# A change to a kernel

A Trainium2 kernel in raw Bass. Each change is traced through the code before it is run; then its result is given, and at the end why.

## The inputs

From the reference program:

~~~python
kernel_name = 'mk_adj_resnorm_d2_adj_r2_676e5a'
_drawn_inputs = setup_inputs
def setup_inputs(seed: int=0):
    np.random.seed(seed)
    _w = jnp.asarray
    def _rec_inputs():
        import jax
        import jax.numpy as jnp
        _gk = jax.random.key(seed)
        x = -0.0002928 + 1 * jax.random.normal(jax.random.fold_in(_gk, 1), (16, 512, 256), jnp.float32)
        _a = jax.random.bernoulli(jax.random.fold_in(_gk, 2), 0.015625, (512, 512))
        _a = jnp.logical_or(_a, jnp.swapaxes(_a, -1, -2))
        _a = jnp.logical_or(_a, jnp.eye(512, dtype=bool))
        adj = _a.astype(jnp.int32)
        return (x, adj)
    x, adj = _rec_inputs()
    def _L0_gnn_setup():
        import jax, jax.numpy as jnp
        import numpy as np
        D_MODEL = 256
        NUM_HEADS = 8
        D_HEAD = D_MODEL // NUM_HEADS
        B, N = (4, 1024)
        key = jax.random.key(seed)
        ks = jax.random.split(key, 10)
        s = 1.0 / np.sqrt(D_MODEL)
        inp = {'h': jax.random.normal(ks[0], (B, N, D_MODEL), dtype=jnp.float32), 'adj': jax.random.randint(ks[1], (N, N), 0, 2, dtype=jnp.int32), 'Wq': jax.random.uniform(ks[2], (D_MODEL, D_MODEL), jnp.float32, -s, s), 'bq': jax.random.uniform(ks[3], (D_MODEL,), jnp.float32, -s, s), 'Wk': jax.random.uniform(ks[4], (D_MODEL, D_MODEL), jnp.float32, -s, s), 'bk': jax.random.uniform(ks[5], (D_MODEL,), jnp.float32, -s, s), 'Wv': jax.random.uniform(ks[6], (D_MODEL, D_MODEL), jnp.float32, -s, s), 'bv': jax.random.uniform(ks[7], (D_MODEL,), jnp.float32, -s, s), 'Wo': jax.random.uniform(ks[8], (D_MODEL, D_MODEL), jnp.float32, -s, s), 'bo': jax.random.uniform(ks[9], (D_MODEL,), jnp.float32, -s, s)}
        return inp
    _L0_gnn_all = _L0_gnn_setup()
    _L0_gnn_in = {k: v for k, v in _L0_gnn_all.items() if k in ('Wq', 'bq', 'Wk', 'bk', 'Wv', 'bv', 'Wo', 'bo')}
    del _L0_gnn_all
    def _L1_gnn_setup():
        import jax, jax.numpy as jnp
        import numpy as np
        B, N, F, F1 = (512, 75, 256, 128)
        NEG = -1000000000.0
        ALPHA = 0.2
        key = jax.random.key(seed)
        k1, k2, k3, k4 = jax.random.split(key, 4)
        X = jax.random.normal(k1, (B, N, F), dtype=jnp.float32)
        A = jax.random.randint(k2, (N, N), 0, 2, dtype=jnp.int32)
        W = jax.random.normal(k3, (F, F1), dtype=jnp.float32) * (1.0 / np.sqrt(F))
        a = jax.random.normal(k4, (2, F1, 1), dtype=jnp.float32) * (1.0 / np.sqrt(F1))
        return {'X': X, 'A': A, 'W': W, 'a': a}
    _L1_gnn_all = _L1_gnn_setup()
    _L1_gnn_in = {k: v for k, v in _L1_gnn_all.items() if k in ('W', 'a')}
    del _L1_gnn_all
    return {'x': x, 'adj': adj, 'L0_gnn_Wq': _L0_gnn_in['Wq'], 'L0_gnn_bq': _L0_gnn_in['bq'], 'L0_gnn_Wk': _L0_gnn_in['Wk'], 'L0_gnn_bk': _L0_gnn_in['bk'], 'L0_gnn_Wv': _L0_gnn_in['Wv'], 'L0_gnn_bv': _L0_gnn_in['bv'], 'L0_gnn_Wo': _L0_gnn_in['Wo'], 'L0_gnn_bo': _L0_gnn_in['bo'], 'L1_gnn_W': _L1_gnn_in['W'], 'L1_gnn_a': _L1_gnn_in['a']}
def setup_inputs(seed=0):
    import zlib
    import numpy as np
    out = dict(_drawn_inputs(seed))
    spreads = {}
    factors = {'L0_gnn_bq': 32.228, 'L0_gnn_bk': 64.0}
    for name, (base, spread) in spreads.items():
        noise = np.random.default_rng([zlib.crc32(name.encode()), seed]).standard_normal(out[name].shape)
        drawn = base * np.exp(spread * noise) if base else spread * noise
        out[name] = jnp.asarray(drawn.astype(out[name].dtype))
    for name, factor in factors.items():
        out[name] = (out[name] * factor).astype(out[name].dtype)
    return out
~~~

## The kernel

This version passes the check below. Parts that the changes do not touch are left out, as marked.

~~~python
from contextlib import ExitStack
import concourse.bass as bass
from concourse import mybir
F32 = mybir.dt.float32
F32R = mybir.dt.float32r
I32 = mybir.dt.int32
ALU = mybir.AluOpType
ACT = mybir.ActivationFunctionType
P = 128
EPS = 1e-5
ALPHA = 0.2
NEG = -1e9
HUGE = 1e30
TOP = 3e38
def gat_kernel(nc, x, adj, Wq, bq, Wk, bk, Wv, bv, Wo, bo, W1, a1, out):
    B, N, D = x.shape
    H = 8
    DH = D // H
    SCALE = float(DH) ** -0.5
    T = N // P
    C = D // P
    O1 = W1.shape[1]
    HALF = N // 2
    U = 2 * H
    G = P // DH
    RING = 4
    LEAD = 3
    EXP_LEAD = 2
# ... lines 29 to 31 left out
    out_view = out.rearrange("b (t p) f -> b p t f", p=P)
    with ExitStack() as ctx:
        def sb(name, shape, dt=F32):
            return ctx.enter_context(nc.sbuf_tensor(name, shape, dt))
        def pb(name, shape):
            return ctx.enter_context(nc.psum_tensor(name, shape, F32))
        def sem(name):
            return ctx.enter_context(nc.semaphore(name))
        ident = sb("ident", [P, P])
        qkv_hi = sb("qkv_hi", [P, 3, C, D], F32R)
# ... lines 42 to 55 stand in the diff
        x_in = sb("x_in", [P, T, D])
        x_bo = sb("x_bo", [P, T, D])
        xt_hi = sb("xt_hi", [P, C, N], F32R)
        xt_lo = sb("xt_lo", [P, C, N], F32R)
        q_hi = sb("q_hi", [P, C, N], F32R)
        q_lo = sb("q_lo", [P, C, N], F32R)
        k_hi = sb("k_hi", [P, C, N], F32R)
        k_lo = sb("k_lo", [P, C, N], F32R)
# ... lines 64 to 68 left out
        row_min = sb("row_min", [P, RING, 2])
# ... lines 70 to 73 left out
        ot_hi = sb("ot_hi", [P, T, N], F32R)
        ot_lo = sb("ot_lo", [P, T, N], F32R)
        y = sb("y", [P, T, D])
        stats = sb("stats", [P, T, 6])
        moments = sb("moments", [P, T, 2])
        neg_mean = sb("neg_mean", [P, T])
        var_eps = sb("var_eps", [P, T])
# ... lines 81 to 93 stand in the diff
        z = sb("z", [P, T, D])
        stats2 = sb("stats2", [P, T, 6])
# ... lines 96 to 106 stand in the diff
        s_adj = sem("s_adj")
        ident_zero = sem("ident_zero")
        ident_done = sem("ident_done")
        v_zero = sem("v_zero")
        w_turned = sem("w_turned")
# ... lines 112 to 117 stand in the diff
        xt_hi_done = sem("xt_hi_done")
        xt_lo_done = sem("xt_lo_done")
# ... lines 120 to 141 left out
        moments_done = sem("moments_done")
        norm_small = sem("norm_small")
# ... lines 144 to 159 stand in the diff
        p1t_copied = sem("p1t_copied")
        pv1_done = sem("pv1_done")
        z_right_done = sem("z_right_done")
        z_left_done = sem("z_left_done")
# ... lines 164 to 166 left out
        z_normed = sem("z_normed")
        stored = sem("stored")
        dve_passed = sem("dve_passed")
        pool_passed = sem("pool_passed")
        def wait(eng, what, count):
            if not (isinstance(count, int) and count <= 0):
                eng.wait_ge(what, count)
        def wait_apart(eng, passed, what, count):
# ... lines 175 to 186 stand in the diff
            for m, w in enumerate((Wq, Wk, Wv)):
                sp.dma_start(w_in[:, m], w.rearrange("(c p) i -> p c i", p=P)).then_inc(s_const, 16)
            sp.dma_start(x_in[:, :, :], x_view[0]).then_inc(x_loaded, 16)
            wo_cols = wo_rows.rearrange("p c (g k d) -> p c g k d", k=2, d=DH)
            for copy in range(2):
                for c in range(C):
                    sp.dma_start(wo_cols[:, c, :, copy, :],
                                 Wo[c * P:(c + 1) * P, :].rearrange("p (g d) -> p g d", d=DH)
                                 ).then_inc(s_wo_rows, 16)
            sp.dma_start(adj_in, adj.rearrange("(t p) n -> p t n", p=P)).then_inc(s_adj, 16)
# ... lines 197 to 207 stand in the diff
                wait(sp, qk_hi_done, 4 * a + 4)
                wait(sp, qk_lo_done, 4 * a + 4)
                wait(sp, scores_done, 2 * (U * (a - 1) + H + G + g + 1))
                for dst, srcs in ((q_stack, (q_hi, q_hi, q_lo, q_lo)), (k_stack, (k_hi, k_lo, k_hi, k_lo))):
                    for r, src in enumerate(srcs):
                        sp.dma_start(dst[DH * r:DH * (r + 1), g:H:G, :].bitcast(F32), src[rows, :, :].bitcast(F32)
# ... lines 214 to 227 stand in the diff
            sp.wait_ge(stored, 16 * B)
# ... lines 229 to 235 stand in the diff
                        mm = nc.tensor.transpose(bank[:, c * D + o * P:c * D + (o + 1) * P],
                                                 w_in[:, m, o, c * P:(c + 1) * P], ident[:, :])
                mm.then_inc(w_turned, 1)
            pe.wait_ge(s_wo_rows, 16 * 4)
            for pair in range(T):
                for o in range(C):
                    mm = nc.tensor.transpose(wo_turned[:, pair, o * P:(o + 1) * P],
                                             wo_rows[:, o, pair * P:(pair + 1) * P], ident[:, :])
            mm.then_inc(w_turned, 1)
            pe.wait_ge(w_lo_done, 4)
            def x_transposed(a, c, bank):
                for t in range(T):
                    mm = nc.tensor.transpose(bank[:, t * P:(t + 1) * P], x_in[:, t, c * P:(c + 1) * P], ident[:, :])
                mm.then_inc(xt_done, 1)
# ... lines 250 to 253 left out
            def qk_tile(matrix, tile, bank):
                cols = slice(tile * P, (tile + 1) * P)
                for c in range(C):
                    mm = three_products(bank[:, :], qkv_hi[:, matrix, c, cols], qkv_lo[:, matrix, c, cols],
                                        xt_hi[:, c, :], xt_lo[:, c, :], c == 0, c == C - 1)
                mm.then_inc(qk_done, 1)
            def v_half(half, bank):
                for i in range(2):
                    rows = slice((2 * half + i) * P, (2 * half + i + 1) * P)
                    for c in range(C):
                        mm = three_products(bank[:, i * D:(i + 1) * D], xt_hi[:, c, rows], xt_lo[:, c, rows],
                                            qkv_hi[:, 2, c, :], qkv_lo[:, 2, c, :], c == 0, c == C - 1)
                mm.then_inc(v_done, 1)
# ... lines 267 to 274 left out
            def probs_transposed(g, u, s):
                wait(pe, normed, 2 * g + s + 1)
                wait(pe, pt_lo_done, 2 * (g - 1) + s + 1)
                for kt in range(T):
                    mm = nc.tensor.transpose(pt_bank[:, s, kt, :], probs[:, u % RING, s, kt * P:(kt + 1) * P],
                                             ident[:, :])
                mm.then_inc(turned, 1)
            def pv(g, u, b):
# ... lines 283 to 286 left out
                if head % 2 == 0:
                    wait(pe, ot_lo_done, (U * b + u) // 2 if isinstance(b, int) else b * (U // 2) + u // 2)
                for kt in range(T):
                    for part in (pt_hi, pt_lo):
                        mm = nc.tensor.matmul(o_bank[:, 0:HALF], v_cols[:, kt, head, :], part[:, u % 2, kt, :],
                                              start=(head % 2 == 0 and kt == 0 and part is pt_hi),
                                              stop=(head % 2 == 1 and kt == T - 1 and part is pt_lo))
                mm.then_inc(pv_done, 1)
            def out_projection(half, i):
                rows = slice((2 * half + i) * P, (2 * half + i + 1) * P)
                for pair in range(T):
                    mm = three_products(m0[:, i * D:(i + 1) * D], ot_hi[:, pair, rows], ot_lo[:, pair, rows],
                                        wo_hi[:, pair, :], wo_lo[:, pair, :], pair == 0, pair == T - 1)
                if i == 1:
                    mm.then_inc(wo_done, 1)
            def x1_transposed(half, bank):
                for c in range(C):
                    for i in range(2):
                        mm = nc.tensor.transpose(bank[:, (c * 2 + i) * P:(c * 2 + i + 1) * P],
                                                 x1[:, 2 * half + i, c * P:(c + 1) * P], ident[:, :])
                mm.then_inc(x1t_done, 1)
            def p1_transposed(t, bank):
                for kt in range(T):
                    mm = nc.tensor.transpose(bank[:, kt * P:(kt + 1) * P], edge[:, t, kt * P:(kt + 1) * P], ident[:, :])
                mm.then_inc(p1_turned, 1)
            def pv1(half, bank):
                for i in range(2):
                    for kt in range(T):
                        mm = nc.tensor.matmul(bank[:, i * P:(i + 1) * P], p1t[:, 2 * half + i, kt * P:(kt + 1) * P],
                                              h[:, kt, :], start=(kt == 0), stop=(kt == T - 1))
                mm.then_inc(pv1_done, 1)
            pe.wait_ge(x_loaded, 16)
            x_transposed(0, 0, m0)
            x_transposed(0, 1, m1)
            pe.wait_ge(xt_hi_done, 2)
            pe.wait_ge(xt_lo_done, 2)
            qk_tile(0, 0, m0)
            qk_tile(1, 0, m1)
            qk_tile(0, 1, m2)
            pe.wait_ge(qk_lo_done, 1)
            qk_tile(1, 1, m0)
            pe.wait_ge(qk_lo_done, 4)
            v_half(0, m0)
            pe.wait_ge(v_new_done, 1)
            v_half(1, m0)
# ... lines 332 to 349 stand in the diff
                            wait(pe, y_done, 2 * c + 1)
                            out_projection(1, 0)
                        if u == 2:
                            out_projection(1, 1)
                        if u == 3:
                            wait(pe, x1_done, 4 * c + 2)
                            wait(pe, z_left_done, 4 * c)
                            x1_transposed(0, m1)
                        if u == 4:
                            wait(pe, x1_done, 4 * c + 4)
                            x1_transposed(1, m2)
# ... lines 361 to 384 stand in the diff
                            qk_tile(0, 0, m0)
                        if u == 8:
                            qk_tile(1, 0, m1)
                        if u == 9:
                            if has_prev:
                                wait(pe, edges_done, 4 * c + 4)
                            qk_tile(0, 1, m2)
# ... lines 392 to 394 left out
                    if has_prev:
                        if u == 11:
                            wait(pe, p1_done, 4 * c + 2)
                            wait(pe, edges_done, 4 * c + 4)
# ... lines 399 to 402 left out
                        if u == 12:
                            wait(pe, p1_done, 4 * c + 4)
# ... lines 405 to 407 left out
                    if has_next:
                        if u == 11:
                            wait(pe, qk_lo_done, 4 * a + 4)
                            v_half(0, m0)
                        if u == 12:
                            wait(pe, v_new_done, 2 * a + 1)
                            v_half(1, m0)
                    if has_prev:
# ... lines 416 to 423 stand in the diff
                            if has_next:
                                wait(pe, v_new_done, 2 * a + 2)
# ... lines 426 to 431 stand in the diff
            act.wait_ge(w_turned, 4)
            for m, bank in enumerate((m0, m1, m2)):
                nc.scalar.activation(qkv_hi[:, m, :, :].rearrange("p c d -> p (c d)"), bank[:, :], ACT.Copy,
                                     scale=(-SCALE if m == 0 else 1.0)).then_inc(w_hi_done, 1)
            nc.scalar.copy(wo_hi[:, :, :], wo_turned).then_inc(w_hi_done, 1)
            def x_hi(a, c, bank):
                wait(act, xt_done, 2 * a + c + 1)
                wait(act, v_done, 2 * a)
                nc.scalar.copy(xt_hi[:, c, :], bank[:, :]).then_inc(xt_hi_done, 1)
# ... lines 441 to 447 left out
            def exponential(g, u, s):
                wait(act, masked, 2 * g + s + 1)
                p = probs[:, u % RING, s, :]
                nc.scalar.activation(p, p, ACT.Exp, bias=row_min[:, u % RING, s:s + 1], scale=-1.0,
                                     accum_out=den[:, u % RING, s:s + 1]).then_inc(exp_done, 1)
            def pt_high(g, u, s):
                wait(act, turned, 2 * g + s + 1)
                if s == 0:
                    wait(act, pv_done, g - 1)
                nc.scalar.copy(pt_hi[:, u % 2, :, s * P:(s + 1) * P], pt_bank[:, s, :, :]).then_inc(pt_hi_done, 1)
            def ot_high(b, pair_of_batch):
                half, pair = divmod(pair_of_batch, T)
                wait(act, pv_done, U * b + 2 * pair_of_batch + 2)
# ... lines 461 to 464 left out
            act.wait_ge(consts_done, 1)
            x_hi(0, 0, m0)
            x_hi(0, 1, m1)
            qk_hi(0, 0, q_hi, 0, bias_q, m0)
            qk_hi(0, 1, k_hi, 0, bias_k, m1)
            qk_hi(0, 2, q_hi, 1, bias_q, m2)
            qk_hi(0, 3, k_hi, 1, bias_k, m0)
# ... lines 472 to 491 stand in the diff
                            wait(act, x1t_done, 2 * c + half + 1)
# ... lines 493 to 516 stand in the diff
                            x_hi(a, 1, m1)
                        if u == 7:
                            qk_hi(a, 0, q_hi, 0, bias_q, m0)
                        if u == 8:
                            qk_hi(a, 1, k_hi, 0, bias_k, m1)
                        if u == 9:
                            qk_hi(a, 2, q_hi, 1, bias_q, m2)
                        if u == 10:
                            qk_hi(a, 3, k_hi, 1, bias_k, m0)
                    if has_prev and u in (11, 12):
                        for t, bank in (((0, m1), (1, m2)), ((2, m1), (3, m2)))[u - 11]:
                            wait(act, p1_turned, 4 * c + t + 1)
                            wait(act, pv1_done, 2 * c)
                            nc.scalar.copy(p1t[:, t, :], bank[:, :]).then_inc(p1t_copied, 1)
            batches(act, iteration)
        @block.vector
# ... lines 533 to 544 stand in the diff
                nc.vector.scalar_tensor_tensor(qkv_lo[:, m, :, :].rearrange("p c d -> p (c d)"), bank[:, :],
                                               (-SCALE if m == 0 else 1.0),
                                               qkv_hi[:, m, :, :].bitcast(F32).rearrange("p c d -> p (c d)"),
                                               ALU.mult, ALU.subtract).then_inc(w_lo_done, 1)
# ... lines 549 to 554 stand in the diff
                                        ).then_inc(xt_lo_done, 1)
            def qk_low(a, n, lo, hi, tile, bias, bank):
                wait(dve, qk_hi_done, 4 * a + n + 1)
                nc.vector.scalar_tensor_tensor(lo[:, tile, :], bank[:, :], bias[:, tile:tile + 1],
                                               hi[:, tile, :].bitcast(F32), ALU.add, ALU.subtract
                                               ).then_inc(qk_lo_done, 1)
            def v_add(a, half, bank):
                wait(dve, v_done, 2 * a + half + 1)
                wait(dve, v_cols_done, 4 * a)
                nc.vector.tensor_tensor(v_new[:, 2 * half:2 * half + 2, :],
                                        bank[:, :].rearrange("p (t d) -> p t d", t=2),
                                        bias_v[:, None, :].broadcast_to([P, 2, D]), ALU.add).then_inc(v_new_done, 1)
            def mask(g, u, s):
                wait(dve, turned, 2 * (g - RING) + s + 1)
                wait_apart(dve, dve_passed, scores_done, 2 * g + s + 1)
                nc.vector.tensor_tensor_reduce(probs[:, u % RING, s, :], s_bank[:, s, :],
                                               mask0[:, 2 * (u // H) + s, :], 1.0, TOP, ALU.add, ALU.min,
                                               row_min[:, u % RING, s:s + 1]).then_inc(masked, 1)
# ... lines 573 to 575 left out
            def pt_low(g, u, s):
                wait(dve, pt_hi_done, 2 * g + s + 1)
                cols = slice(s * P, (s + 1) * P)
                nc.vector.tensor_tensor(pt_lo[:, u % 2, :, cols], pt_bank[:, s, :, :],
                                        pt_hi[:, u % 2, :, cols].bitcast(F32), ALU.subtract).then_inc(pt_lo_done, 1)
            def ot_low(b, pair_of_batch):
                half, pair = divmod(pair_of_batch, T)
                wait(dve, ot_hi_done, 8 * b + pair_of_batch + 1)
                cols = slice(half * HALF, (half + 1) * HALF)
                nc.vector.tensor_tensor(ot_lo[:, pair, cols], o_bank[:, 0:HALF], ot_hi[:, pair, cols].bitcast(F32),
                                        ALU.subtract).then_inc(ot_lo_done, 1)
            def residual(b, half):
                wait(dve, wo_done, 2 * b + half + 1)
                wait(dve, x_bo_done, 2 * b + half + 1)
                wait(dve, x1_done, 4 * (b - 1) + 2 * half + 2)
# ... lines 591 to 613 stand in the diff
                wait(dve, z_right_done, c + 1)
                tiles = (2 * half, 2 * half + 1)
                for t in tiles:
                    nc.vector.scalar_tensor_tensor(z[:, t, 0:O1], bank[:, (t % 2) * P:(t % 2 + 1) * P],
                                                   rden1[:, t:t + 1], x1[:, t, 0:O1], ALU.mult, ALU.add
                                                   ).then_inc(z_left_done, 1)
                for t in tiles:
                    wait(dve, z_left_done, 4 * c + t + 1)
                    nc.vector.bn_stats(stats2[:, t, :], z[:, t, :]).then_inc(stats2_done, 1)
                for t in tiles:
                    wait_apart(dve, dve_passed, stats2_done, 4 * c + t + 1)
                    nc.vector.bn_aggr(moments2[:, t, :], stats2[:, t, :]).then_inc(moments2_done, 1)
# ... lines 626 to 628 left out
            qk_low(0, 1, k_lo, k_hi, 0, bias_k, m1)
            qk_low(0, 2, q_lo, q_hi, 1, bias_q, m2)
            qk_low(0, 3, k_lo, k_hi, 1, bias_k, m0)
            v_add(0, 0, m0)
            v_add(0, 1, m0)
            for g in range(LEAD):
                for s in range(2):
# ... lines 636 to 642 stand in the diff
                    if has_main and (u + NORM_LEAD < U or has_next):
                        reciprocal(g + NORM_LEAD, (u + NORM_LEAD) % U)
# ... lines 645 to 696 stand in the diff
            nc.gpsimd.memset(ident[:, :], 0.0).then_inc(ident_zero, 1)
            nc.gpsimd.memset(v_cols[:, :, :, :].bitcast(F32), 0.0).then_inc(v_zero, 1)
            pool.wait_ge(ident_zero, 1)
            nc.gpsimd.affine_select(out=ident[:, :], in_=ident[:, :], compare_op=ALU.not_equal, fill=1.0, base=0,
                                    pattern=[[-1, P]], channel_multiplier=1).then_inc(ident_done, 1)
            pool.wait_ge(v_zero, 1)
            def v_split(a, pair):
                wait(pool, v_new_done, 2 * a + 2)
                wait_apart(pool, pool_passed, pv_done, U * (a - 1) + H + 2 * pair + 2)
# ... lines 706 to 725 left out
            def inverse_deviation(moms, rows, small, before):
                nc.gpsimd.tensor_scalar(neg_mean[:, rows], moms[:, rows, 0], -1.0, 1.0, ALU.mult, ALU.mult
                                        ).then_inc(small, 1)
                nc.gpsimd.tensor_scalar(var_eps[:, rows], moms[:, rows, 1], EPS, 1.0, ALU.add, ALU.mult
                                        ).then_inc(small, 1)
                wait(pool, small, before + 2)
                nc.gpsimd.tensor_tensor(rstd[:, rows], var_eps[:, rows], neg_half[:, rows], ALU.pow
# ... lines 733 to 742 stand in the diff
                                            ALU.add, ALU.mult).then_inc(x1_done, 1)
            def second_norm(c, half):
                rows = slice(2 * half, 2 * half + 2)
                wait(pool, x1_done, 4 * c + 4)
                wait_apart(pool, pool_passed, moments2_done, 4 * c + 2 * half + 2)
                inverse_deviation(moments2, rows, norm2_small, 6 * c + 3 * half)
                wait_apart(pool, pool_passed, norm2_small, 6 * c + 3 * half + 3)
                for t in (2 * half, 2 * half + 1):
                    nc.gpsimd.tensor_scalar(z[:, t, :], z[:, t, :], neg_mean[:, t:t + 1], rstd[:, t:t + 1],
                                            ALU.add, ALU.mult).then_inc(z_normed, 1)
            def add_bo(b, half):
                rows = slice(2 * half, 2 * half + 2)
                wait(pool, x_loaded, 16 * (b + 1))
# ... lines 756 to 788 stand in the diff
                    if has_next:
                        if u == 13:
# ... lines 791 to 798 stand in the diff
_OUTS = [((16, 512, 256), 'float32')]
# ... lines 800 to 816 left out
~~~

## The check

Each version is built for the chip and then run in the instruction-level simulator with its race detector on. The run must end, and the outputs must be finite and agree with the reference within bounds. A version can fail by a data race, a semaphore race, a deadlock, NaN or inf, wrong values, a read of memory that it has not written, or a refusal by the build. The simulator fills memory that was never written with NaN and refuses most reads of bytes that still belong to an earlier tile.

## Change 1, to the kernel above

~~~diff
--- before.py
+++ after.py
@@ -42,14 +42,12 @@
         qkv_lo = sb("qkv_lo", [P, 3, C, D], F32R)
         wo_hi = sb("wo_hi", [P, T, D], F32R)
         wo_lo = sb("wo_lo", [P, T, D], F32R)
-        w1 = sb("w1", [P, C, O1])
+        w1 = sb("w1", [P, C, O1 + 1])
+        w1_neigh = sb("w1_neigh", [P, C, P])
         bias_q = sb("bias_q", [P, C])
         bias_k = sb("bias_k", [P, C])
         bias_v = sb("bias_v", [P, D])
         bias_o = sb("bias_o", [P, D])
-        a_self = sb("a_self", [P, O1])
-        a_neigh = sb("a_neigh", [P, 1])
-        a_neigh_cols = sb("a_neigh_cols", [P, P])
         mask0 = sb("mask0", [P, T, N], mybir.dt.bfloat16)
         mask1 = sb("mask1", [P, T, N])
         neg_half = sb("neg_half", [P, T])
@@ -81,13 +79,10 @@
         rstd = sb("rstd", [P, T])
         x1 = sb("x1", [P, T, D])
         x1t = sb("x1t", [P, C, N])
-        ht = sb("ht", [P, N])
         h = sb("h", [P, T, O1])
-        h_prod = sb("h_prod", [P, T, O1])
-        att_self = sb("att_self", [P, T])
+        neg_self = sb("neg_self", [P, T])
         edge = sb("edge", [P, T, N])
-        edge_max = sb("edge_max", [P, T])
-        neg_edge_max = sb("neg_edge_max", [P, T])
+        edge_min = sb("edge_min", [P, T])
         den1 = sb("den1", [P, T])
         rden1 = sb("rden1", [P, T])
         p1t = sb("p1t", [P, T, N])
@@ -96,11 +91,15 @@
         moments2 = sb("moments2", [P, T, 2])
         w_in = edge[:, :, :].rearrange("p a b -> p (a b)").rearrange("p (m c i) -> p m c i", m=4, c=C)
         wo_rows = p1t[:, 0:2, :]
+        a_rows = x1t[:, 0, 0:2 * O1].rearrange("p (a o) -> p a o", a=2)
+        a_prod = x1t[:, 1, 0:O1]
+        w1_a = row_min[:, 0:2, :]
         adj_in = probs[:, 0:2, :, :].bitcast(I32).rearrange("p r s n -> p (r s) n")
         s_bank = pb("s_bank", [P, 2, N])
         pt_bank = pb("pt_bank", [P, 2, T, P])
         o_bank = pb("o_bank", [P, N])
         m0, m1, m2 = (pb(f"m{i}", [P, N]) for i in range(3))
+        h_bank = m0[:, 0:3 * (O1 + 1)].rearrange("p (t o) -> p t o", t=3)
         wo_turned = pt_bank[:, :, :, :].rearrange("p s k q -> p (s k q)").rearrange("p (g o) -> p g o", g=T)
         s_const = sem("s_const")
         s_wo_rows = sem("s_wo_rows")
@@ -112,6 +111,7 @@
         w_hi_done = sem("w_hi_done")
         w_lo_done = sem("w_lo_done")
         consts_done = sem("consts_done")
+        w1_steps = sem("w1_steps")
         x_loaded = sem("x_loaded")
         x_bo_done = sem("x_bo_done")
         xt_done = sem("xt_done")
@@ -144,16 +144,13 @@
         x1_done = sem("x1_done")
         x1t_done = sem("x1t_done")
         x1t_copied = sem("x1t_copied")
-        ht_done = sem("ht_done")
-        ht_copied = sem("ht_copied")
         h_done = sem("h_done")
         h_copied = sem("h_copied")
-        self_done = sem("self_done")
+        self_copied = sem("self_copied")
         neigh_done = sem("neigh_done")
         edges_done = sem("edges_done")
         leaky_done = sem("leaky_done")
         edges_masked = sem("edges_masked")
-        edge_max_done = sem("edge_max_done")
         p1_done = sem("p1_done")
         rden1_done = sem("rden1_done")
         p1_turned = sem("p1_turned")
@@ -175,12 +172,12 @@
             if not (isinstance(count, int) and count <= 0):
                 eng.wait_ge(what, count).then_inc(passed, 1)
         def batches(eng, iteration):
-            iteration(0, has_next=True, has_main=True, has_prev=False)
-            iteration(1, has_next=True, has_main=True, has_prev=True)
+            iteration(0, has_next=True, has_main=True, has_prev=False, has_late=False)
+            iteration(1, has_next=True, has_main=True, has_prev=True, has_late=False)
             with eng.Fori(2, B - 1) as b:
-                iteration(b, has_next=True, has_main=True, has_prev=True)
-            iteration(B - 1, has_next=False, has_main=True, has_prev=True)
-            iteration(B, has_next=False, has_main=False, has_prev=True)
+                iteration(b, has_next=True, has_main=True, has_prev=True, has_late=True)
+            iteration(B - 1, has_next=False, has_main=True, has_prev=True, has_late=True)
+            iteration(B, has_next=False, has_main=False, has_prev=True, has_late=True)
         block = ctx.enter_context(nc.Block())
         @block.sync
         def _(sp):
@@ -197,11 +194,10 @@
             with nc.allow_non_contiguous_dma("a few small constants"):
                 sp.dma_start(bias_q[:, :], bq.rearrange("(c p) -> p c", p=P)).then_inc(s_const, 16)
                 sp.dma_start(bias_k[:, :], bk.rearrange("(c p) -> p c", p=P)).then_inc(s_const, 16)
-                sp.dma_start(a_neigh[:, :], a1[1]).then_inc(s_const, 16)
             sp.dma_start(bias_v[:, :], bv.partition_broadcast(P)).then_inc(s_const, 16)
             sp.dma_start(bias_o[:, :], bo.partition_broadcast(P)).then_inc(s_const, 16)
-            sp.dma_start(a_self[:, :], a1[0].rearrange("o k -> (o k)").partition_broadcast(P)).then_inc(s_const, 16)
-            sp.dma_start(w1[:, :, :], W1.rearrange("(c p) o -> p c o", p=P)).then_inc(s_const, 16)
+            sp.dma_start(a_rows, a1.rearrange("a o k -> a (o k)").partition_broadcast(P)).then_inc(s_const, 16)
+            sp.dma_start(w1[:, :, 0:O1], W1.rearrange("(c p) o -> p c o", p=P)).then_inc(s_const, 16)
             def stack(a, heads_of):
                 g = heads_of
                 rows = slice(DH * g, DH * (g + 1))
@@ -214,14 +210,17 @@
                                      ).then_inc(stacked[g], 16)
             for g in range(G):
                 stack(0, g)
-            def iteration(b, has_next, has_main, has_prev):
+            def iteration(b, has_next, has_main, has_prev, has_late):
+                if has_late:
+                    wait(sp, z_normed, 4 * b - 4)
+                    sp.dma_start(out_view[b - 2], z[:, :, :]).then_inc(stored, 16)
                 if has_next:
                     wait(sp, x_bo_done, 2 * b + 2)
                     wait(sp, xt_done, 2 * b + 2)
                     sp.dma_start(x_in[:, :, :], x_view[b + 1]).then_inc(x_loaded, 16)
                     for g in range(G):
                         stack(b + 1, g)
-                if has_prev:
+                if not has_main:
                     wait(sp, z_normed, 4 * b)
                     sp.dma_start(out_view[b - 1], z[:, :, :]).then_inc(stored, 16)
             batches(sp, iteration)
@@ -229,7 +228,7 @@
         @block.tensor
         def _(pe):
             pe.wait_ge(ident_done, 1)
-            pe.wait_ge(s_const, 16 * 10)
+            pe.wait_ge(s_const, 16 * 9)
             for m, bank in enumerate((m0, m1, m2)):
                 for c in range(C):
                     for o in range(C):
@@ -332,18 +331,21 @@
             for g in range(LEAD):
                 for s in range(2):
                     scores(g, g, 0, s)
-            def iteration(b, has_next, has_main, has_prev):
+            def iteration(b, has_next, has_main, has_prev, has_late):
                 a, c = b + 1, b - 1
                 for u in range(U):
                     g = U * b + u
                     for s in range(2):
                         if has_main and (u + LEAD < U or has_next):
                             scores(g + LEAD, (u + LEAD) % U, b if u + LEAD < U else a, s)
-                    for s in range(2):
-                        if has_main:
-                            probs_transposed(g, u, s)
+                    if has_main:
+                        probs_transposed(g, u, 0)
                     if (has_main and u > 0) or (has_prev and u == 0):
                         pv(g - 1, (u - 1) % U, b if u > 0 else c)
+                    if has_main:
+                        probs_transposed(g, u, 1)
+                    if has_late and u == 0:
+                        pv1(1, m2)
                     if has_prev:
                         if u == 1:
                             wait(pe, ot_lo_done, 8 * c + 8)
@@ -361,24 +363,25 @@
                         if u == 5:
                             wait(pe, x1t_copied, 2 * c + 2)
                             wait(pe, y_done, 2 * c + 2)
+                            for t in range(T):
+                                dst = m0[:, t * (O1 + 1):(t + 1) * (O1 + 1)] if t < 3 else m1[:, 0:O1 + 1]
+                                for k in range(C):
+                                    mm = nc.tensor.matmul(dst, x1t[:, k, t * P:(t + 1) * P], w1[:, k, :],
+                                                          start=(k == 0), stop=(k == C - 1))
+                            mm.then_inc(h_done, 1)
+                        if u == 6:
                             for k in range(C):
-                                mm = nc.tensor.matmul(m0[:, :], w1[:, k, :], x1t[:, k, :],
+                                mm = nc.tensor.matmul(m2[:, :], w1_neigh[:, k, :], x1t[:, k, :],
                                                       start=(k == 0), stop=(k == C - 1))
-                            mm.then_inc(ht_done, 1)
-                        if u == 6:
-                            wait(pe, ht_copied, c + 1)
-                            for t in range(T):
-                                mm = nc.tensor.transpose(m1[:, t * P:(t + 1) * P], ht[:, t * P:(t + 1) * P], ident[:, :])
-                            mm.then_inc(h_done, 1)
-                            nc.tensor.matmul(m2[:, :], a_neigh_cols[:, :], ht[:, :], start=True, stop=True
-                                             ).then_inc(neigh_done, 1)
+                            mm.then_inc(neigh_done, 1)
                     if has_next:
                         if u == 6:
                             wait(pe, x_loaded, 16 * (a + 1))
                             wait(pe, v_new_done, 2 * a)
+                            if has_prev:
+                                wait(pe, h_copied, 2 * c + 2)
+                                wait(pe, self_copied, 2 * c + 2)
                             x_transposed(a, 0, m0)
-                            if has_prev:
-                                wait(pe, h_copied, c + 1)
                             x_transposed(a, 1, m1)
                         if u == 7:
                             wait(pe, xt_lo_done, 2 * a + 2)
@@ -416,8 +419,6 @@
                         if u == 13:
                             wait(pe, p1t_copied, 4 * c + 4)
                             pv1(0, m1)
-                        if u == 14:
-                            pv1(1, m2)
                     if has_main:
                         if u == 14:
                             wait(pe, ot_lo_done, 8 * b + 4)
@@ -426,6 +427,8 @@
                             out_projection(0, 0)
                         if u == 15:
                             out_projection(0, 1)
+                if not has_main:
+                    pv1(1, m2)
             batches(pe, iteration)
         @block.scalar
         def _(act):
@@ -472,20 +475,21 @@
             for g in range(EXP_LEAD):
                 for s in range(2):
                     exponential(g, g, s)
-            def iteration(b, has_next, has_main, has_prev):
+            def iteration(b, has_next, has_main, has_prev, has_late):
                 a, c = b + 1, b - 1
                 for u in range(U):
                     g = U * b + u
-                    for s in range(2):
-                        if has_main:
-                            pt_high(g, u, s)
-                    for s in range(2):
-                        if has_main and (u + EXP_LEAD < U or has_next):
-                            exponential(g + EXP_LEAD, (u + EXP_LEAD) % U, s)
+                    if has_main:
+                        pt_high(g, u, 0)
                     if has_main and u % 2 == 0 and u > 0:
                         ot_high(b, u // 2 - 1)
                     if has_prev and u == 0:
                         ot_high(c, H - 1)
+                    if has_main:
+                        pt_high(g, u, 1)
+                    for s in range(2):
+                        if has_main and (u + EXP_LEAD < U or has_next):
+                            exponential(g + EXP_LEAD, (u + EXP_LEAD) % U, s)
                     if has_prev:
                         if u in (3, 4):
                             half, bank = ((0, m1), (1, m2))[u - 3]
@@ -493,24 +497,21 @@
                             nc.scalar.copy(x1t[:, :, half * HALF:(half + 1) * HALF],
                                            bank[:, :].rearrange("p (c n) -> p c n", c=C)).then_inc(x1t_copied, 1)
                         if u == 5:
-                            wait(act, ht_done, c + 1)
-                            nc.scalar.copy(ht[:, :], m0[:, :]).then_inc(ht_copied, 1)
-                        if u == 6:
                             wait(act, h_done, c + 1)
                             wait(act, z_right_done, c)
                             wait(act, pv1_done, 2 * c)
-                            nc.scalar.copy(h[:, :, :], m1[:, :].rearrange("p (t o) -> p t o", t=T)
-                                           ).then_inc(h_copied, 1)
+                            nc.scalar.copy(h[:, 0:3, :], h_bank[:, :, 0:O1]).then_inc(h_copied, 1)
+                            nc.scalar.copy(h[:, 3, :], m1[:, 0:O1]).then_inc(h_copied, 1)
                         if u in (7, 8):
                             for t in (0, 1) if u == 7 else (2, 3):
                                 wait(act, neigh_done, c + 1)
-                                wait(act, self_done, 4 * c + t + 1)
+                                wait(act, self_copied, 2 * c + 2)
                                 nc.scalar.activation(edge[:, t, :], m2[:, :], ACT.Identity,
-                                                     bias=att_self[:, t:t + 1]).then_inc(edges_done, 1)
-                        for t in {9: (0, 1), 10: (2,), 11: (3,)}.get(u, ()):
-                            wait(act, edge_max_done, 4 * c + t + 1)
-                            nc.scalar.activation(edge[:, t, :], edge[:, t, :], ACT.Exp, bias=neg_edge_max[:, t:t + 1],
-                                                 scale=1.0, accum_out=den1[:, t:t + 1]).then_inc(p1_done, 1)
+                                                     bias=neg_self[:, t:t + 1], scale=-1.0).then_inc(edges_done, 1)
+                        for t in {10: (0, 1), 11: (2, 3)}.get(u, ()):
+                            wait(act, edges_masked, 4 * c + t + 1)
+                            nc.scalar.activation(edge[:, t, :], edge[:, t, :], ACT.Exp, bias=edge_min[:, t:t + 1],
+                                                 scale=-1.0, accum_out=den1[:, t:t + 1]).then_inc(p1_done, 1)
                     if has_next:
                         if u == 6:
                             x_hi(a, 0, m0)
@@ -533,12 +534,9 @@
         def _(dve):
             dve.wait_ge(s_adj, 16)
             nc.vector.tensor_scalar(mask0[:, :, :], adj_in, 0, HUGE, ALU.is_equal, ALU.mult)
-            nc.vector.tensor_scalar(mask1[:, :, :], adj_in, -NEG, NEG, ALU.mult, ALU.add).then_inc(consts_done, 1)
-            dve.wait_ge(s_const, 16 * 10)
-            nc.vector.memset(a_neigh_cols[:, :], 0.0).then_inc(consts_done, 1)
-            nc.vector.memset(neg_half[:, :], -0.5)
-            dve.wait_ge(consts_done, 2)
-            nc.vector.tensor_scalar(a_neigh_cols[:, :], a_neigh_cols[:, :], a_neigh[:, 0:1], None, ALU.add)
+            nc.vector.tensor_scalar(mask1[:, :, :], adj_in, NEG, -NEG, ALU.mult, ALU.add).then_inc(consts_done, 1)
+            dve.wait_ge(s_const, 16 * 9)
+            nc.vector.memset(neg_half[:, :], -0.5).then_inc(consts_done, 1)
             nc.vector.tensor_scalar(bias_q[:, :], bias_q[:, :], -SCALE, None, ALU.mult).then_inc(consts_done, 1)
             for m, bank in enumerate((m0, m1, m2)):
                 dve.wait_ge(w_hi_done, m + 1)
@@ -549,6 +547,17 @@
             dve.wait_ge(w_hi_done, 4)
             nc.vector.tensor_tensor(wo_lo[:, :, :], wo_turned, wo_hi[:, :, :].bitcast(F32), ALU.subtract
                                     ).then_inc(w_lo_done, 1)
+            nc.vector.memset(w1_neigh[:, :, :], 0.0).then_inc(w1_steps, 1)
+            for part in range(2):
+                for k in range(C):
+                    nc.vector.tensor_tensor_reduce(a_prod, w1[:, k, 0:O1], a_rows[:, part, :], 1.0, 0.0, ALU.mult, ALU.add,
+                                                   w1_a[:, part, k:k + 1]).then_inc(w1_steps, 1)
+                    dve.wait_ge(w1_steps, 2 * part + k + 2)
+            for k in range(C):
+                nc.vector.tensor_scalar(w1[:, k, O1:O1 + 1], w1_a[:, 0, k:k + 1], -1.0, None, ALU.mult)
+                nc.vector.tensor_scalar(w1_neigh[:, k, :], w1_neigh[:, k, :], w1_a[:, 1, k:k + 1], None, ALU.add
+                                        ).then_inc(w1_steps, 1)
+            dve.wait_ge(w1_steps, 7)
             def x_low(a, c, bank):
                 wait(dve, xt_hi_done, 2 * a + c + 1)
                 nc.vector.tensor_tensor(xt_lo[:, c, :], bank[:, :], xt_hi[:, c, :].bitcast(F32), ALU.subtract
@@ -591,23 +600,22 @@
                 rows = slice(2 * half, 2 * half + 2)
                 nc.vector.tensor_tensor(y[:, rows, :], m0[:, :].rearrange("p (t d) -> p t d", t=2),
                                         x_bo[:, rows, :], ALU.add).then_inc(y_done, 1)
-            def row_moments(b, half):
+            def row_stats(b, half):
                 wait(dve, y_done, 2 * b + half + 1)
                 for t in (2 * half, 2 * half + 1):
                     nc.vector.bn_stats(stats[:, t, :], y[:, t, :]).then_inc(stats_done, 1)
+            def row_moments(b, half):
                 wait_apart(dve, dve_passed, stats_done, 4 * b + 2 * half + 2)
                 for t in (2 * half, 2 * half + 1):
                     nc.vector.bn_aggr(moments[:, t, :], stats[:, t, :]).then_inc(moments_done, 1)
-            def edge_mask(c, t):
+            def leaky(c, t):
                 wait(dve, edges_done, 4 * c + t + 1)
                 nc.vector.scalar_tensor_tensor(edge[:, t, :], edge[:, t, :], ALPHA, edge[:, t, :],
-                                               ALU.mult, ALU.max).then_inc(leaky_done, 1)
+                                               ALU.mult, ALU.min).then_inc(leaky_done, 1)
+            def edge_mask(c, t):
                 wait_apart(dve, dve_passed, leaky_done, 4 * c + t + 1)
-                nc.vector.tensor_tensor_reduce(edge[:, t, :], edge[:, t, :], mask1[:, t, :], 1.0, -TOP,
-                                               ALU.add, ALU.max, edge_max[:, t:t + 1]).then_inc(edges_masked, 1)
-                wait(dve, edges_masked, 4 * c + t + 1)
-                nc.vector.tensor_scalar(neg_edge_max[:, t:t + 1], edge_max[:, t:t + 1], -1.0, None, ALU.mult
-                                        ).then_inc(edge_max_done, 1)
+                nc.vector.tensor_tensor_reduce(edge[:, t, :], edge[:, t, :], mask1[:, t, :], 1.0, TOP,
+                                               ALU.add, ALU.min, edge_min[:, t:t + 1]).then_inc(edges_masked, 1)
             def left_output(c, half, bank):
                 wait(dve, pv1_done, 2 * c + half + 1)
                 wait(dve, rden1_done, c + 1)
@@ -636,7 +644,7 @@
                     mask(g, g, s)
             for g in range(NORM_LEAD):
                 reciprocal(g, g)
-            def iteration(b, has_next, has_main, has_prev):
+            def iteration(b, has_next, has_main, has_prev, has_late):
                 a, c = b + 1, b - 1
                 for u in range(U):
                     g = U * b + u
@@ -645,52 +653,58 @@
                     for s in range(2):
                         if has_main and (u + LEAD < U or has_next):
                             mask(g + LEAD, (u + LEAD) % U, s)
-                    for s in range(2):
-                        if has_main:
-                            pt_low(g, u, s)
-                    if has_main and u % 2 == 0 and u > 0:
-                        ot_low(b, u // 2 - 1)
-                    if has_prev and u == 0:
-                        ot_low(c, H - 1)
+                    if has_late and u == 1:
+                        left_output(c - 1, 1, m2)
                     if has_prev:
                         if u == 0:
+                            residual(c, 0)
+                        if u == 1:
+                            row_stats(c, 0)
                             row_moments(c, 0)
-                        if u == 2:
+                        if u == 3:
                             residual(c, 1)
+                            row_stats(c, 1)
                             row_moments(c, 1)
                         if u == 6:
-                            wait(dve, h_copied, c + 1)
-                            for t in range(T):
-                                nc.vector.tensor_tensor_reduce(h_prod[:, t, :], h[:, t, :], a_self[:, :], 1.0, 0.0,
-                                                               ALU.mult, ALU.add, att_self[:, t:t + 1]
-                                                               ).then_inc(self_done, 1)
-                        if 7 <= u <= 10:
-                            edge_mask(c, u - 7)
+                            wait(dve, h_done, c + 1)
+                            nc.vector.tensor_copy(neg_self[:, 0:3], h_bank[:, :, O1]).then_inc(self_copied, 1)
+                            nc.vector.tensor_copy(neg_self[:, 3:4], m1[:, O1:O1 + 1]).then_inc(self_copied, 1)
+                        if u in (8, 9):
+                            leaky(c, 2 * (u - 8))
+                            leaky(c, 2 * (u - 8) + 1)
+                        if u in (9, 10):
+                            edge_mask(c, 2 * (u - 9))
+                            edge_mask(c, 2 * (u - 9) + 1)
                         if u == 12:
                             wait(dve, p1_done, 4 * c + 4)
                             nc.vector.reciprocal(rden1[:, :], den1[:, :]).then_inc(rden1_done, 1)
                         if u == 14:
                             left_output(c, 0, m1)
-                        if u == 15:
-                            left_output(c, 1, m2)
                     if has_next:
-                        if u == 6:
+                        if u == 7:
                             x_low(a, 0, m0)
                             x_low(a, 1, m1)
-                        if u == 7:
+                        if u == 8:
                             qk_low(a, 0, q_lo, q_hi, 0, bias_q, m0)
-                        if u == 8:
+                        if u == 9:
                             qk_low(a, 1, k_lo, k_hi, 0, bias_k, m1)
-                        if u == 9:
+                        if u == 10:
                             qk_low(a, 2, q_lo, q_hi, 1, bias_q, m2)
-                        if u == 10:
+                        if u == 11:
                             qk_low(a, 3, k_lo, k_hi, 1, bias_k, m0)
-                        if u == 11:
+                        if u == 12:
                             v_add(a, 0, m0)
-                        if u == 12:
+                        if u == 13:
                             v_add(a, 1, m0)
-                    if has_main and u == 15:
-                        residual(b, 0)
+                    if has_main and u % 2 == 0 and u > 0:
+                        ot_low(b, u // 2 - 1)
+                    if has_prev and u == 0:
+                        ot_low(c, H - 1)
+                    for s in range(2):
+                        if has_main:
+                            pt_low(g, u, s)
+                if not has_main:
+                    left_output(c, 1, m2)
             batches(dve, iteration)
         @block.gpsimd
         def _(pool):
@@ -733,10 +747,10 @@
                                         ).then_inc(small, 1)
             def first_norm(c, half):
                 rows = slice(2 * half, 2 * half + 2)
-                wait(pool, z_normed, 4 * c)
+                wait(pool, z_normed, 4 * c - 2 + 2 * half)
                 wait_apart(pool, pool_passed, moments_done, 4 * c + 2 * half + 2)
                 inverse_deviation(moments, rows, norm_small, 6 * c + 3 * half)
-                wait(pool, z_left_done, 4 * c)
+                wait(pool, z_left_done, 4 * c - 2 + 2 * half)
                 wait_apart(pool, pool_passed, norm_small, 6 * c + 3 * half + 3)
                 for t in (2 * half, 2 * half + 1):
                     nc.gpsimd.tensor_scalar(x1[:, t, :], y[:, t, :], neg_mean[:, t:t + 1], rstd[:, t:t + 1],
@@ -756,33 +770,35 @@
                 wait(pool, y_done, 2 * (b - 1) + half + 1)
                 nc.gpsimd.tensor_tensor(x_bo[:, rows, :], x_in[:, rows, :], bias_o[:, None, :].broadcast_to([P, 2, D]),
                                         ALU.add).then_inc(x_bo_done, 1)
-            pool.wait_ge(consts_done, 3)
+            pool.wait_ge(consts_done, 2)
             for pair in range(T):
                 v_split(0, pair)
             for g in range(NORM_LEAD):
                 normalize(g, g)
-            def iteration(b, has_next, has_main, has_prev):
+            def iteration(b, has_next, has_main, has_prev, has_late):
                 a, c = b + 1, b - 1
                 for u in range(U):
                     g = U * b + u
                     if has_main and (u + NORM_LEAD < U or has_next):
                         normalize(g + NORM_LEAD, (u + NORM_LEAD) % U)
+                    if has_late and u == 2:
+                        second_norm(c - 1, 1)
                     if has_prev:
-                        if u == 0:
+                        if u == 1:
                             first_norm(c, 0)
                         if u == 3:
                             first_norm(c, 1)
-                        if u == 8:
-                            wait(pool, h_copied, c + 1)
+                        if u == 10:
+                            wait(pool, h_copied, 2 * c + 2)
                             wait(pool, stored, 16 * c)
                             nc.gpsimd.tensor_tensor(z[:, :, O1:D], h[:, :, :], x1[:, :, O1:D], ALU.add
                                                     ).then_inc(z_right_done, 1)
                     if has_main:
-                        if u == 1:
+                        if u == 0:
                             add_bo(b, 0)
-                        if u == 2:
+                        if u == 4:
                             add_bo(b, 1)
-                        if u == 4 and has_prev:
+                        if u == 2 and has_prev:
                             v_split(b, 2)
                         if u == 5 and has_prev:
                             v_split(b, 3)
@@ -791,8 +807,10 @@
                             v_split(a, 0)
                         if u == 14:
                             v_split(a, 1)
-                    if has_prev and u in (14, 15):
-                        second_norm(c, u - 14)
+                    if has_prev and u == 15:
+                        second_norm(c, 0)
+                if not has_main:
+                    second_norm(c, 1)
             batches(pool, iteration)
 _INS = ['x', 'adj', 'L0_gnn_Wq', 'L0_gnn_bq', 'L0_gnn_Wk', 'L0_gnn_bk', 'L0_gnn_Wv', 'L0_gnn_bv', 'L0_gnn_Wo',
         'L0_gnn_bo', 'L1_gnn_W', 'L1_gnn_a']
~~~

### Trace

1. The hunks, in order.
- SBUF: `w1` grows to 129 columns; `w1_neigh`, `neg_self`, `edge_min` are new; `ht`, `h_prod`, `a_*` go.
- Aliases: `a_rows`, `a_prod` in `x1t`; `w1_a` in `row_min`; `h_bank` is `m0[:, 0:387]`.
- Semaphores: `w1_steps`, `self_copied` added; four removed.
- `batches`: new flag `has_late`, true from b=2.
- SP: fewer constant loads; batch b-2 stored at the head of iteration b.
- PE: `s_const` 9 loads; `pv` between the two transposes; `pv1(1, m2)` moved to u=0; h into `m0`/`m1` at u=5; neighbour term into `m2` at u=6.
- ACT: reordered; two h copies at u=5; negated edge logits.
- DVE: `mask1` sign, W1·a setup, `neg_self` copies at u=6, most steps one unit later.
- Pool: `consts_done` 2, norm waits, moved steps.

2. `s_const`: 3 weights, `bias_q`, `bias_k`, `bias_v`, `bias_o`, `a_rows`, `w1` make 9, matching `16 * 9`. `consts_done` still receives three DVE increments (`mask1`, the `neg_half` memset, `bias_q`). Pool's wait for 2 covers `neg_half`, and Pool's next wait, `v_new_done`, lies later still.

3. W1·a setup. The memset gives `w1_steps` 1; the four reduces give 2 to 5, each followed by `wait_ge(w1_steps, 2 * part + k + 2)` = 2, 3, 4, 5; the last loop gives 6, 7, and 7 is awaited. Does `mask` overwrite `row_min` while `w1_a` is read? It is issued after `wait_ge(w1_steps, 7)`. Column 128 of `w1` is written here for both k. `x1t` is first overwritten in iteration 1, far behind this setup.

4. Arithmetic. Column 128 of each h tile is −(x1·W1·a[0]). `m2` holds x1·W1·a[1] on every row. ACT forms −neigh − self = −e. `min(0.2·(−e), −e)` is −leaky(e). `mask1` = adj·(−1e9) + 1e9, so 0 on an edge and 1e9 off it. `exp(edge_min − edge)` is exp(logit − max). The softmax is unchanged.

5. The new matmuls. Tiles t=0,1,2 write columns 0–128, 129–257, 258–386 of `m0`: 1548 bytes, inside one bank, each start a multiple of 4 bytes. The Trainium skill, "PSUM — Partial Sum Buffer", states that a starting matmul clears written-bits over the bank but not data. Each group finishes both k before the next starts, so no partial sum is lost. Before the writes, `x1t_copied` 2c+2 frees `m1` and `m2`, and `y_done` 2c+2 frees `m0`.

6. Readers of the h result, b=1, c=0. PE: `mm.then_inc(h_done, 1)` gives 1.
- ACT, u=5: `wait(act, h_done, c + 1)`, then `nc.scalar.copy(h[:, 0:3, :], h_bank[:, :, 0:O1])` and `nc.scalar.copy(h[:, 3, :], m1[:, 0:O1])`.
- DVE, u=6: `wait(dve, h_done, c + 1)`, then `tensor_copy(neg_self[:, 0:3], h_bank[:, :, O1])` and `tensor_copy(neg_self[:, 3:4], m1[:, O1:O1 + 1])`.
Both engines read `m0` and `m1` on all 128 partitions. The removed DVE block carried `wait(dve, h_copied, c + 1)` and read SBUF only; that wait went with it.

7. Does another wait order DVE's copies behind ACT's? DVE's last waits before them:
- u=5 `pt_low` needs `pt_hi_done` of unit 5, which ACT issues ahead of the h copies.
- u=6 `mask` of unit 9 needs `turned` of unit 5 and `scores_done` of unit 9. PE issues those scores at the top of u=6; its `h_copied` wait comes later in u=6, ahead of `x_transposed`.
- u=6 `reciprocal(g + NORM_LEAD)`: its body and `NORM_LEAD` are left out.
In the other direction ACT first waits on `self_copied` at u=7. No printed line orders the two pairs of reads. The same PSUM page states that ScalarE and VectorE on one bank and quadrant collide, reads against reads and at disjoint columns too. The overlap is plausible in time as well: both are released shortly after `h_done`. This is an unordered bank access, first met at b=1 and repeated every batch.

8. After those reads. With `has_next`, PE waits `h_copied` and `self_copied` at 2c+2 (2 for c=0) before writing `m0`, `m1`. At b=15 and b=16 there is no `x_transposed`; later writers follow `p1_done`, which lies behind `self_copied` and ACT's queue.

9. Late half of the second layer. At b=2, PE u=0 runs `pv1(1, m2)` for batch 0; `p1t_copied` 4 was awaited at u=13 of b=1. DVE u=1 runs `left_output(0, 1, m2)` on `pv1_done` 2. `x1_transposed(1, m2)` at u=4 follows `wait(pe, z_left_done, 4 * c)` = 4. ACT's `pv1_done` 2c = 2 protects `h` and `p1t`. At b=16 the tail blocks finish batch 15: `pv1_done` 32, `z_normed` 64.

10. Stores. SP at b=2 waits `z_normed` 4, reached at Pool u=2, and stores batch 0. Pool u=10 waits `stored` 16c = 16 before writing `z`; `left_output` waits `z_right_done`. At b=16 SP stores batch 14 on 60 and batch 15 on 64; 16 stores meet `16 * B`.

11. Norm waits, c=1. `first_norm(1, 0)` at u=1 needs `z_normed` 2 and `z_left_done` 2, both from b=1, and touches rows 0–1. `second_norm(0, 1)` at u=2 uses rows 2–3; `first_norm(1, 1)` at u=3 waits 4 and 4. The shared `neg_mean` and `rstd` rows stay apart.

12. Cycles? `residual(c, 0)` at DVE u=0 needs `wo_done` from the previous u=15 and feeds `add_bo(b, 0)` and PE u=1. `ot_low` at u needs `ot_high`, which needs `pv` of unit u−1, issued after `probs_transposed(u, 0)`, whose `pt_lo_done` came at DVE u−1. PE u=7 needs `x_low` at DVE u=7, whose `mask` needs scores issued earlier in PE u=7. Edge chain: ACT 7–8, `leaky` 8–9, `edge_mask` 9–10, Exp 10–11, PE 11–12. `v_half(0)` at PE u=11 needs `qk_low` at DVE u=11, placed before `pt_low`. Some PE waits at u=10 to 12 are left out. Every printed wait points backward.

13. Weighing. Counts, aliases, arithmetic and schedule close. The one open fault is step 7: ScalarE and VectorE read `m0` and `m1` released by `h_done` alone, from iteration 1 on. The forecast is a data race in the form of a PSUM bank conflict; the omitted `reciprocal` wait is a place that could still order them.

Verdict before the run: it fails with a data race (chance of passing: 27 in 100).

### Result

The version failed with a data race.

~~~text
PsumBankConflict: PSUM bank conflict (core 0): DVE READ(m0) and the earlier Activation READ(m0) both use PSUM bank 5, partitions 0-31, and nothing orders them: the earlier instruction is Activation instruction #121 and engine DVE is only synchronized with Activation instructions through #120.
Prior Instruction I-3188 : ACT TensorCopy wait:S[h_done]>=1 out=[dt.float32@h_set:[[512, 128], [1, 384]]] in=[dt.float32@m0_set:[[512, 128], [129, 3], [1, 128]]]  update:S[h_copied]++1
Current Instruction I-4378 : DVE TensorCopy wait:S[h_done]>=1 out=[dt.float32@neg_self_set:[[4, 128], [1, 3]]] in=[dt.float32@m0_set+128:[[512, 128], [129, 3]]]  update:S[self_copied]++1
~~~

## Trying a fix

Steps 6 and 7 found this fault: I-3188, Activation's read of `m0` into `h`, and I-4378, DVE's read for `neg_self`, both wait only `h_done` 1. DVE needs ACT's two `h_copied` increments, `2 * c + 2`; that also orders the `m1` pair.

~~~diff
--- before.py
+++ after.py
@@ -667,5 +667,5 @@
                             row_moments(c, 1)
                         if u == 6:
-                            wait(dve, h_done, c + 1)
+                            wait(dve, h_copied, 2 * c + 2)
                             nc.vector.tensor_copy(neg_self[:, 0:3], h_bank[:, :, O1]).then_inc(self_copied, 1)
                             nc.vector.tensor_copy(neg_self[:, 3:4], m1[:, O1:O1 + 1]).then_inc(self_copied, 1)
~~~

At c=0 the wait is for 2, reached only after ACT has read both banks; ACT itself waited `h_done`, so PE's writes stay ordered too. ACT's copies at u=5 need nothing from DVE's u=6 copies, and PE awaits `self_copied` only afterwards, so no cycle appears. What remains is a hidden second fault: `qk_low` moved one unit later, and PE's reuse of `m1` and `m2` at u=11 rests partly on left-out lines. That risk is moderate. Chance of passing: 80 in 100.

The patched version passed the check.

The run confirms that the printed fault is gone and that no second fault shows in the check; the patched version was not run on a chip, and no run reported the `m1` pair. The patch cures the fault and keeps the change. It gives up the overlap of VectorE's read of `m0` with ScalarE's copy from `m1`, which sit in different banks.

## Why change 1 failed

The deciding rule comes from the Trainium skill, "PSUM — Partial Sum Buffer": two engines on one bank and quadrant at once collide, read against read and at disjoint columns included. Before the change, the VectorE block at u=6 waited on `h_copied` and read `h` in SBUF. By that page, a run on a chip would raise `PSUM_COLLISION` with status 1004 and mostly read wrong data whenever the reads overlap in time (not run).

The trace in hindsight. Steps 6 and 7 decided it, and they hold. Steps 7 and 13 left open whether the omitted `reciprocal` orders the reads. The message settles that it does not: VectorE is synchronized with ScalarE only through #120, one short of the copy at #121; #120 is likely the last `exponential` of u=5. The remark in step 7 that overlap in time is plausible was a guess, not run. Step 12 rested partly on left-out PE waits; the patched version passed with them unchanged.

To carry over. When a change lets two engines access the same quadrant of one PSUM bank, whether they read or write, check that semaphores order the two accesses against each other, directly or through a chain of waits. A shared wait on the matmul's semaphore does not do so by itself, and disjoint columns give no protection.
